# A change to a kernel

A Trainium2 kernel in Tile. Each change is traced through the code before it is run; then its result is given, and at the end why.

## The inputs

The reference program's inputs, by name, type and shape:

~~~text
L0_attn_resid: float32 [4, 512, 512]
L0_attn_Wq: float32 [512, 512]
L0_attn_Wk: float32 [512, 128]
L0_attn_Wv: float32 [512, 128]
L0_attn_Wo: float32 [512, 512]
L0_ffn_W_gate: float32 [1376, 512]
L0_ffn_W_up: float32 [1376, 512]
L0_ffn_W_down: float32 [512, 1376]
~~~

## The kernel

This version passes the check below.

~~~python
import math
from collections import deque
from contextlib import ExitStack
import numpy as np
import concourse.bass as bass
import concourse.tile as tile
from concourse import mybir
from concourse.bass import ts
from concourse.masks import make_identity
from concourse._compat import with_exitstack
F32 = mybir.dt.float32
AF = mybir.ActivationFunctionType
ALU = mybir.AluOpType
PSUM = bass.MemoryType.PSUM
B, T, D = 4, 512, 512
NH, NKV, DH = 32, 8, 16
FF = 1376
P = 128
NT = T // P
NK = D // P
NF = (FF + P - 1) // P
EPS = 1e-5
MASKED = -1e30
BIG = 3.0e38
HEAD_ROWS = np.array(
    [
        (4 * (4 * t + r) + 2 * u + hf) * DH + d
        for t in range(2)
        for u in range(2)
        for r in range(4)
        for hf in range(2)
        for d in range(DH)
    ]
)
KEY_ROWS = np.array([(4 * t + r) * DH + d for r in range(4) for t in range(2) for d in range(DH)])
ROTATE = [16 * hf + (d + 8) % 16 for hf in range(2) for d in range(DH)]
SWAP = [(d + 16) % 32 for d in range(32)]
GROUPS = [(b, m, hf) for b in range(B) for m in range(4) for hf in range(2)]
def rope_table():
    f = np.float32
    idx = np.arange(0, DH, 2, dtype=f) / f(DH)
    freq = f(1.0 / (2.0 * math.pi)) * np.power(f(500000.0), -idx)
    factor, lo, hi, length = f(32.0), f(1.0), f(4.0), f(1024.0)
    scaled = np.where(freq < lo / length, freq / factor, freq)
    smooth = np.clip((length * freq - lo) / (hi - lo), f(0.0), f(1.0))
    mixed = (f(1.0) - smooth) * (freq / factor) + smooth * freq
    freq = np.where((freq >= lo / length) & (freq <= hi / length), mixed, scaled).astype(f)
    phase = f(2.0 * math.pi) * np.arange(T, dtype=f)[None, :] * freq[:, None]
    cos, sin = np.cos(phase), np.sin(phase)
    row = np.arange(P)
    d = row % DH
    sign = np.where(d < DH // 2, -1.0, 1.0).astype(f)[:, None]
    first = (row % 32 < DH).astype(f)[:, None]
    ones = [(row % 32 == at).astype(f)[:, None] for at in (16, 0)]
    return np.concatenate([cos[d % 8], sin[d % 8] * sign, first, f(1.0) - first, *ones], axis=1).astype(f)
@with_exitstack
def preln_block_kernel(
    ctx: ExitStack,
    tc: tile.TileContext,
    x: bass.AP,
    wq: bass.AP,
    wk: bass.AP,
    wv: bass.AP,
    wo: bass.AP,
    wg: bass.AP,
    wu: bass.AP,
    wd: bass.AP,
    rope: bass.AP,
    out: bass.AP,
):
    nc = tc.nc
    const = ctx.enter_context(tc.tile_pool(name="const", bufs=1))
    work = ctx.enter_context(tc.tile_pool(name="work", bufs=1))
    small = ctx.enter_context(tc.tile_pool(name="small", bufs=4))
    ps_sc = ctx.enter_context(tc.tile_pool(name="ps_sc", bufs=1, space=PSUM))
    ps_av = ctx.enter_context(tc.tile_pool(name="ps_av", bufs=1, space=PSUM))
    ps_mm = ctx.enter_context(tc.tile_pool(name="ps_mm", bufs=3, space=PSUM))
    dram = ctx.enter_context(tc.tile_pool(name="dram", bufs=1, space=bass.MemoryType.DRAM))
    ctx.enter_context(tc.manual_schedule())
    ident = const.tile([P, P], F32, name="ident")
    make_identity(nc, ident)
    neghalf = const.tile([P, 1], F32, name="neghalf")
    nc.gpsimd.memset(neghalf, -0.5)
    mask = const.tile([P, T], F32, name="mask")
    nc.gpsimd.memset(mask, 0.0)
    nc.gpsimd.affine_select(
        out=mask[:, T - P :],
        in_=mask[:, T - P :],
        compare_op=ALU.is_ge,
        fill=MASKED,
        base=0,
        pattern=[[-1, P]],
        channel_multiplier=1,
    )
    shared = const.tile([P, 3, 2, NK, P], F32, name="shared")
    flat = shared.rearrange("p a b k m -> p (a b k m)")
    wq_sb = flat[:, : NK * D].rearrange("p (k m) -> p k m", k=NK)
    wk_sb, wv_sb = shared[:, 2, 0, :, :], shared[:, 2, 1, :, :]
    wo_sb = const.tile([P, NK, D], F32, name="wo_sb")
    wd_sb = const.tile([P, NF, D], F32, name="wd_sb")
    rope_sb = const.tile([P, 2 * T + 4], F32, name="rope_sb")
    cos, sin = rope_sb[:, 0:T], rope_sb[:, T : 2 * T]
    first, second, one16, one0 = (rope_sb[:, 2 * T + n : 2 * T + n + 1] for n in range(4))
    halves = (first, second)
    low = [const.tile([P, 32], F32, name=f"low{n}") for n in range(3)]
    lowest = [dram.tile([P, 32], F32, name=f"lowest{n}") for n in range(2)]
    homes = [const.tile([P, NF, T], F32, name=f"home{n}") for n in range(3)] + [wd_sb]
    spill = dram.tile([P, NF, T], F32, name="spill")
    def values(n):
        return homes[n][:, 8:11, :].rearrange("p a c -> p (a c)").rearrange("p (j g d) -> p j g d", j=NT, g=NKV)
    cx = [const.tile([P, T], F32, name=f"cx{m}") for m in range(4)]
    e0 = const.tile([P, 4, T], F32, name="e0")
    e1 = const.tile([P, 4, T], F32, name="e1")
    e2 = const.tile([P, 4, 2 * P], F32, name="e2")
    xnTs = [const.tile([P, NK, T], F32, name=f"xnT{n}") for n in range(2)]
    xnT_of = {0: xnTs[0], 1: homes[3][:, :NK, :], 2: xnTs[0], 3: xnTs[1]}
    flip = [dram.tile([D, T], F32, name=f"flip{n}") for n in range(2)]
    pairs = [ps_sc.tile([P, 2, T], F32, name=f"sc{n}") for n in range(2)]
    plain, less = pairs
    av = ps_av.tile([P, T], F32, name="av")
    def load_w(t, src):
        nc.sync.dma_start(out=t, in_=src.rearrange("(k p) m -> p k m", p=P))
    full = deque()
    thin = [True]
    def emptied(n):
        for _ in range(n):
            for _, step in full.popleft():
                step()
    def bank():
        emptied(max(len(full) - 1, 0))
        return ps_mm.tile([P, T], F32, tag="mm", name="mm")
    xr = {}
    def load_xr(b, i):
        t = work.tile([P, D], F32, tag="xr", name="xr", bufs=6)
        nc.sync.dma_start(out=t, in_=x[b, ts(i, P), :])
        xr[b, i] = t
    def statistics(src):
        st = small.tile([P, 6], F32, tag="st", name="st")
        mv = small.tile([P, 2], F32, tag="mv", name="mv")
        rstd = small.tile([P, 1], F32, tag="rstd", name="rstd")
        nc.vector.bn_stats(st, src)
        nc.vector.bn_aggr(mv, st)
        nc.vector.tensor_scalar(rstd, mv[:, 1:2], EPS, None, ALU.add)
        nc.gpsimd.tensor_tensor(rstd, rstd, neghalf, ALU.pow)
        return src, mv, rstd
    def normalised(dst, found, by_act=False):
        src, mv, rstd = found
        if by_act:
            shift = mv[:, 1:2]
            nc.vector.tensor_scalar(shift, mv[:, 0:1], rstd, -1.0, ALU.mult, ALU.mult)
            nc.scalar.activation(dst, src, AF.Identity, bias=shift, scale=rstd)
        else:
            nc.vector.tensor_scalar(dst, src, mv[:, 0:1], rstd, ALU.subtract, ALU.mult)
    aside, later, later_act = deque(), deque(), deque()
    soon = deque()
    def do(queue, n=1):
        for _ in range(min(n, len(queue))):
            queue.popleft()[1]()
    def odd_steps(us, banks=True):
        for n in range(len(soon)):
            left, step = soon.popleft()
            if left > 0:
                soon.append((left - 1, step))
            else:
                aside.appendleft(step)
        while True:
            queue = (unread and later) or aside or (banks and full and full[0]) or later
            if not queue:
                return
            us -= queue[0][0]
            if us < -0.15:
                return
            do(queue)
            if full and not full[0]:
                full.popleft()
    narrow = [False]
    def product_of(out, lhsT, rhs, start, stop):
        if not narrow[0]:
            nc.tensor.matmul(out, lhsT=lhsT, rhs=rhs, start=start, stop=stop)
            return
        for c in range(0, out.shape[0], 32):
            nc.tensor.matmul(out[c : c + 32], lhsT=lhsT[:, c : c + 32], rhs=rhs, start=start, stop=stop)
    def transposed(xn, i, xnT):
        pt = bank()
        for k in range(NK):
            nc.tensor.transpose(pt[:, ts(k, P)], xn[:, ts(k, P)], ident)
        src = pt.rearrange("p (k q) -> p k q", k=NK)
        if i % 2 and not thin[0]:
            nc.vector.tensor_copy(xnT[:, :, ts(i, P)], src)
        else:
            nc.scalar.copy(xnT[:, :, ts(i, P)], src)
    def flipped(xn, i, n, dst, last=NT - 1):
        t = work.tile([P, D], F32, tag="g", name="xt", bufs=2)
        nc.vector.transpose(t, xn)
        turned = flip[n].rearrange("(c d) (i r s) -> i r d c s", d=32, r=4, s=32)
        for r in range(4):
            rows = t[32 * r : 32 * r + 32, :]
            nc.sync.dma_start(out=turned[i, r], in_=rows.rearrange("d (c s) -> d c s", s=32))
        for a in [i - 1, i] if i == last else [i - 1] if i > 0 else []:
            nc.sync.dma_start(out=dst[:, :, ts(a, P)], in_=flip[n].rearrange("(k p) t -> p k t", p=P)[:, :, ts(a, P)])
    def portions(products, finish, n=2):
        made = {}
        def part(a):
            if a == 0:
                made["ps"] = bank()
            for step in products[len(products) * a // n : len(products) * (a + 1) // n]:
                step(made["ps"])
            if a == n - 1:
                full.append(deque(finish(made["ps"])))
                if not thin[0]:
                    emptied(len(full))
        return [lambda a=a: part(a) for a in range(n)]
    def projected(w, m, xnT, finish):
        def product(ps, k, at):
            product_of(ps[:, at], w[:, k, ts(m, P)], xnT[:, k, at], k == 0, k == NK - 1)
        steps = [lambda ps, k=k, h=h: product(ps, k, ts(h, 2 * P)) for h in range(2) for k in range(NK)]
        return [(0.43, step) for step in portions(steps, finish, 8)]
    def rotated(ps, dst, engine=nc.gpsimd):
        rot = work.tile([P, T], F32, tag="rot", name="rot", bufs=4)
        def sines():
            nc.vector.stream_shuffle(rot, ps, ROTATE)
            engine.tensor_tensor(rot, rot, sin, ALU.mult)
        def cosines():
            nc.vector.tensor_tensor(dst, ps, cos, ALU.mult)
            engine.tensor_tensor(dst, dst, rot, ALU.add)
        return [(0.73, sines), (0.69, cosines)]
    def both_steps(measure, norm, flip, tiles=range(NT), norm_us=0.6, flip_us=0.75):
        for i in tiles:
            yield 1.05, lambda i=i: measure(i)
            for a in [i - 1, i] if i == NT - 1 else [i - 1] if i > 0 else []:
                yield norm_us, lambda a=a: norm(a)
                yield flip_us, lambda a=a: flip(a)
    def both_steps_apart(measure, norm, flip, flip_us):
        steps = {"m": (1.05, measure), "n": (0.2, norm), "f": (flip_us, flip)}
        for kind, i in ("m0", "m1", "n0", "m2", "f0", "n1", "m3", "f1", "n2", "n3", "f2", "f3"):
            cost, step = steps[kind]
            yield cost, lambda step=step, i=int(i): step(i)
    def projections(b, n, early=False):
        home, xa, found, xn, ready = homes[n], {}, {}, {}, []
        xnT = xnT_of[b]
        def load(i):
            if early:
                xa[i] = xr[b, i]
            else:
                xa[i] = work.tile([P, D], F32, tag="xa", name="xa", bufs=4)
                nc.sync.dma_start(out=xa[i], in_=x[b, ts(i, P), :])
        def measure(i):
            found[i] = statistics(xa[i])
        def norm(i):
            xn[i] = work.tile([P, D], F32, tag="xa", name="xa", bufs=4) if early else xa[i]
            normalised(xn[i], found[i], by_act=b > 1)
        def flip(i):
            if b % 2:
                flipped(xn[i], i, 1, xnT)
            ready.append(i)
        def keys():
            def finish(ps):
                kr = work.tile([P, T], F32, tag="rot", name="kr", bufs=4)
                def spread():
                    ks = work.tile([P, T], F32, tag="rot", name="ks", bufs=4)
                    nc.vector.stream_shuffle(ks, kr, SWAP)
                    for t, hf, src in ((0, 0, kr), (1, 1, kr), (0, 1, ks), (1, 0, ks)):
                        nc.gpsimd.tensor_scalar(
                            home[:, 4 + 2 * t + hf, :], src, halves[hf], (one16, one0)[hf], ALU.mult, ALU.add
                        )
                last = spread if early else lambda: soon.append((1, (0.75, spread)))
                return [*rotated(ps, kr, nc.vector if early else nc.gpsimd), (0.0, last)]
            return projected(wk_sb, 0, xnT, finish)
        def vals():
            def product(ps, i, k):
                product_of(ps[:, ts(i, P)], xnT[:, k, ts(i, P)], wv_sb[:, k, :], k == 0, k == NK - 1)
            def finish(ps):
                def copy():
                    nc.scalar.copy(
                        values(n)[:, :, :, DH : 2 * DH].rearrange("p i g d -> p (i g) d"),
                        ps.rearrange("p (a d) -> p a d", d=DH),
                    )
                return [(0.0, copy)]
            steps = [lambda ps, i=i, k=k: product(ps, i, k) for i in range(NT) for k in range(NK)]
            return [(0.45, step) for step in portions(steps, finish, 8)]
        def queries(m):
            engine = nc.vector if early and m == 0 else nc.gpsimd
            return projected(wq_sb, m, xnT, lambda ps: rotated(ps, home[:, m, :], engine))
        def begin():
            for i in range(NT):
                load(i)
            if b > 1:
                aside.extend(both_steps_apart(measure, norm, flip, 0.75 if b % 2 else 0.0))
            else:
                aside.extend(both_steps(measure, norm, flip, flip_us=0.75 if b % 2 else 0.0))
        def tail(i):
            while i not in ready:
                do(aside)
            if b % 2 == 0:
                transposed(xn[i], i, xnT)
        turned = [(0.0 if b % 2 else 0.45, lambda i=i: tail(i)) for i in range(NT)]
        rest = [*keys(), *queries(0), *vals()]
        for m in range(1, 4):
            rest += queries(m)
        return (0.0, begin), turned, rest
    def attended(b, by_pe=()):
        found, xn, ready = {}, {}, []
        def measure(i):
            found[i] = statistics(xr[b, i])
        def norm(i):
            xn[i] = work.tile([P, D], F32, tag="xa", name="xn", bufs=4)
            normalised(xn[i], found[i])
        def flip(i):
            if i not in by_pe:
                flipped(xn[i], i, b % 2, xnTs[0], last=NT - 1 - len(by_pe))
            ready.append(i)
        def outp(i):
            def product(ps, m):
                do(later, len(later))
                product_of(ps, cx[m][:, ts(i, P)], wo_sb[:, m, :], m == 0, m == 3)
            def finish(ps):
                def add():
                    nc.vector.tensor_tensor(xr[b, i], ps, xr[b, i], ALU.add)
                    aside.extend(both_steps(measure, norm, flip, [i]))
                return [(0.69, add)]
            return [(1.72, step) for step in portions([lambda ps, m=m: product(ps, m) for m in range(4)], finish)]
        def tail():
            while NT - 1 not in ready:
                do(aside)
            for i in by_pe:
                transposed(xn[i], i, xnTs[0])
        def begin():
            if (b, 0) not in xr:
                for i in range(NT):
                    load_xr(b, i)
        first = [(0.0, begin), *(step for i in range(NT) for step in outp(i))]
        return first, [(0.45 * len(by_pe), tail)]
    wgu = {}
    def load_f(c):
        if c >= B * NF or c in wgu:
            return
        f = c % NF
        n = min(P, FF - f * P)
        t = shared[:, (c + 2) % 3, :, :, :]
        for a, w in enumerate((wg, wu)):
            load_w(t[:, a, :, :n], w[:, f * P : f * P + n])
        wgu[c] = t
    def hidden(b, n):
        gs = {}
        def half(f, a):
            c = b * NF + f
            m = min(P, FF - f * P)
            def product(ps, k):
                if a == 0 and k == 0:
                    load_f(c + 2)
                product_of(ps[:m, :], wgu[c][:, a, k, :m], xnTs[0][:, k, :], k == 0, k == NK - 1)
            def finish(ps):
                return [(0.69, lambda: gated(ps))]
            def gated(ps):
                if a == 0:
                    gs[f] = work.tile([P, T], F32, tag="g", name="g", bufs=2)
                    nc.scalar.activation(gs[f][:m, :], ps[:m, :], AF.Tanh, scale=0.5)
                    nc.vector.scalar_tensor_tensor(gs[f][:m, :], gs[f][:m, :], 1.0, ps[:m, :], ALU.add, ALU.mult)
                else:
                    nc.vector.tensor_tensor(homes[n][:m, f, :], ps[:m, :], gs[f][:m, :], ALU.mult)
            return [(1.72, step) for step in portions([lambda ps, k=k: product(ps, k) for k in range(NK)], finish)]
        return [step for f in range(NF) for a in range(2) for step in half(f, a)]
    def down(b, n, tiles=range(NT)):
        py = {}
        def part(i, lo, hi):
            if lo == 0:
                py[i] = bank()
            for f in range(lo, hi):
                m = min(P, FF - f * P)
                product_of(py[i], homes[n][:m, f, ts(i, P)], wd_sb[:m, f, :], f == 0, f == NF - 1)
            if hi == NF:
                nc.vector.scalar_tensor_tensor(xr[b, i], py[i], 0.5, xr[b, i], ALU.mult, ALU.add)
                nc.sync.dma_start(out=out[b, ts(i, P), :], in_=xr[b, i])
        for i in tiles:
            for lo, hi in ((0, 2), (2, 4), (4, 6), (6, 8), (8, NF)):
                yield 0.858 * (hi - lo), lambda i=i, lo=lo, hi=hi: part(i, lo, hi)
    qa = {}
    def masked(g):
        if g >= len(GROUPS):
            return
        b, m, hf = GROUPS[g]
        qa[g] = work.tile([P, T], F32, tag="qa", name="qa", bufs=3)
        nc.gpsimd.tensor_scalar(qa[g], homes[HOME[b]][:, m, :], halves[hf], 1.0, ALU.mult, ALU.mult)
    def keys_of(g):
        b, m, hf = GROUPS[g]
        return homes[HOME[b]][:, 4 + 2 * (m // 2) + hf, :]
    def rows_of(r):
        return slice(32 * r, 32 * r + 32)
    def plain_score(g, r, i, dst):
        k = keys_of(g)[rows_of(r), : P * (i + 1)]
        nc.tensor.matmul(dst, lhsT=qa[g][rows_of(r), ts(i, P)], rhs=k, start=True, stop=True)
    def less_score(g, r, j, dst):
        k = keys_of(g)[rows_of(r), ts(j, P)]
        nc.tensor.matmul(dst, lhsT=k, rhs=qa[g][rows_of(r), P * j :], start=True, stop=True)
    def both_scores(h, g, visit):
        for c, i, j, heads in visit:
            for r in heads:
                if h < len(GROUPS):
                    plain_score(h, r, i, plain[:, r % 2, c : c + P * (i + 1)])
                else:
                    less_score(g, r, j, plain[:, r % 2, c : c + T - P * j])
            for r in (2, 3) if heads[0] == 0 else (0, 1):
                less_score(g, r, j, less[:, r % 2, c : c + T - P * j])
    def greatest(g, r, i, src):
        n = P * (i + 1)
        junk = work.tile([P, T], F32, tag="junk", name="junk")
        nc.vector.tensor_tensor_reduce(
            out=junk[:, :n],
            in0=src,
            in1=mask[:, T - n :],
            scale=-1.0,
            scalar=BIG,
            op0=ALU.add,
            op1=ALU.min,
            accum_out=low[g % 3][:, NT * r + i : NT * r + i + 1],
        )
    def all_greatest(h, visit):
        if h < len(GROUPS):
            for c, i, j, heads in visit:
                for r in heads:
                    greatest(h, r, i, plain[:, r % 2, c : c + P * (i + 1)])
    def last_visit(h, g):
        for r in range(4):
            less_score(g, r, 2, pairs[r // 2][:, r % 2, : 2 * P])
        for r in range(4):
            if h < len(GROUPS):
                plain_score(h, r, 1, pairs[r // 2][:, r % 2, 2 * P :])
        for n in (0, 1):
            heads = slice(2 * n, 2 * n + 2)
            exponentials(e2[:, heads, :], pairs[n][:, :, : 2 * P])
            causal(e2, 0, heads)
        masked(g + 3)
        if h < len(GROUPS):
            for r in range(4):
                greatest(h, r, 1, pairs[r // 2][:, r % 2, 2 * P :])
    def turned_round(g):
        if g >= len(GROUPS):
            return
        t = small.tile([P, 32], F32, tag="turned", name="turned", bufs=2)
        nc.vector.transpose(t, low[g % 3])
        nc.sync.dma_start(out=lowest[g % 2], in_=t)
    def laid_out(g):
        if g >= len(GROUPS):
            return
        rows = qa[g].rearrange("(r s) (i a q) -> r s i a q", r=4, i=NT, a=4)[:, 16 * (1 - GROUPS[g][2])]
        src = lowest[g % 2].rearrange("(a u r i) q -> u i r a q", a=4, u=2, r=4)[0]
        for i in range(NT):
            nc.sync.dma_start(out=rows[:, i], in_=src[i])
    def exponentials(dst, src):
        nc.scalar.activation(dst, src, AF.Exp, scale=1.0 / math.sqrt(DH))
    def causal(e, c, heads=slice(0, 4)):
        nc.gpsimd.affine_select(
            out=e[:, heads, c : c + P],
            in_=e[:, heads, c : c + P],
            compare_op=ALU.is_ge,
            fill=0.0,
            base=0,
            pattern=[[0, heads.stop - heads.start], [1, P]],
            channel_multiplier=-1,
        )
    us = {}
    unread = []
    def averages(g):
        b, m, hf = GROUPS[g]
        v = values(HOME[b])
        while unread:
            do(later)
        for j, e, c in ((0, e0, 0), (1, e1, 0), (3, e1, 3 * P), (2, e2, 0)):
            n = T - P * j
            for r in range(4):
                nc.tensor.matmul(
                    av[32 * r : 32 * r + 32, P * j :],
                    lhsT=v[:, j, 4 * (m // 2) + r, DH * (1 - hf) : DH * (3 - hf)],
                    rhs=e[:, r, c : c + n],
                    start=j == 0,
                    stop=j == 2,
                )
        def low_half():
            us[m] = work.tile([P, T], F32, tag="us", name="us", bufs=2)
            nc.scalar.mul(cx[m], av, first)
            nc.scalar.mul(us[m], av, second)
        def high_half():
            nc.vector.scalar_tensor_tensor(cx[m], av, second, cx[m], ALU.mult, ALU.add)
        def high_sums():
            unread.clear()
            nc.vector.scalar_tensor_tensor(us[m], av, first, us[m], ALU.mult, ALU.add)
        def inverse():
            turned = work.tile([P, T], F32, tag="inv", name="inv", bufs=2)
            nc.vector.transpose(turned, us[m])
            us[m, "t"] = turned.rearrange("p (c h s) -> p c h s", h=2, s=DH)
            us[m, "r"] = small.tile([P, T // 32, 2], F32, tag="inverse", name="inverse", bufs=2)
            for h in range(2):
                nc.vector.reciprocal(us[m, "r"][:, :, h : h + 1], us[m, "t"][:, :, 1 - h, 0:1])
        def copies():
            nc.vector.tensor_copy(us[m, "t"], us[m, "r"].unsqueeze(3).broadcast_to([P, T // 32, 2, DH]))
        def scaled():
            nc.vector.transpose(us[m], us[m, "t"].rearrange("p c h s -> p (c h s)"))
            nc.gpsimd.tensor_tensor(cx[m], cx[m], us[m], ALU.mult)
        if hf == 0:
            later_act.append((0.0, low_half))
        else:
            unread.append(m)
            later.extend(((0.75, high_half), (0.75, high_sums), (1.1, inverse), (0.5, copies), (0.75, scaled)))
    HOME = {0: 0, 1: 1, 2: 2, 3: 1}
    def load_columns(t, src, lo, hi):
        nc.sync.dma_start(out=t[:, :, lo:hi], in_=src[:, lo:hi].rearrange("(k p) m -> p k m", p=P))
    for i in range(NT):
        load_xr(0, i)
    nc.gpsimd.memset(values(0), 1.0)
    for t in low:
        nc.gpsimd.memset(t, 0.0)
    load_w(wk_sb, wk)
    nc.sync.dma_start(out=rope_sb, in_=rope)
    load_columns(wq_sb, wq, 0, P)
    (begin1, turned1, rest1), (begin2, turned2, rest2), (begin3, turned3, rest3) = (
        projections(b, b) for b in range(1, B)
    )
    begin, turned, start = projections(0, 0, early=True)
    begin[1]()
    do(aside, len(aside))
    begin1[1]()
    load_w(wv_sb, wv)
    load_columns(wq_sb, wq, P, D)
    load_w(wo_sb, wo)
    thin[0] = False
    for cost, step in turned:
        step()
    for cost, step in start[:4]:
        step()
    do(aside, 6)
    for cost, step in start[4:16]:
        step()
    masked(0)
    masked(1)
    do(aside, 3)
    for cost, step in start[16:28]:
        step()
    low_heads, high_heads = (0, 1), (2, 3)
    visits = (
        ((0, 3, 0, low_heads),),
        ((0, 3, 0, high_heads),),
        ((0, 2, 1, low_heads), (3 * P, 0, 3, low_heads)),
        ((0, 2, 1, high_heads), (3 * P, 0, 3, high_heads)),
    )
    def fill(steps, upto, done):
        while steps and done + steps[0][0] / 2 <= upto:
            cost, step = steps.popleft()
            step()
            done += cost
            if not thin[0]:
                do(aside, 2)
        return done
    thin[0] = True
    opening = deque([*start[28:], *turned1, begin2, *rest1[:16]])
    each = sum(cost for cost, _ in opening) / 6
    done = 0.0
    for h in range(2):
        for n, entries in enumerate((((0, 3),), ((0, 2), (3 * P, 0)), ((0, 1),))):
            for c, i in entries:
                for r in range(4):
                    plain_score(h, r, i, pairs[r // 2][:, r % 2, c : c + P * (i + 1)])
            for r in range(4):
                for c, i in entries:
                    greatest(h, r, i, pairs[r // 2][:, r % 2, c : c + P * (i + 1)])
            if n == 2:
                turned_round(h)
            odd_steps((1.5, 1.0, 2.7 - h)[n])
            if h == 0:
                nc.gpsimd.memset(values(n + 1), 1.0)
            done = fill(opening, each * (3 * h + n + 1), done)
        if h == 0:
            laid_out(0)
            masked(2)
    for cost, step in opening:
        step()
    def slot(b, steps):
        steps = deque(steps)
        total = sum(cost for cost, _ in steps)
        done, part = 0.0, 0.0
        groups = range(8 * b, 8 * b + 8)
        thin[0] = b == 0
        narrow[0] = True
        def gap(n):
            nonlocal done, part
            part += total * ((0.2, 0.225, 0.2875, 0.2875)[n] if thin[0] else 0.2) / 8
            done = fill(steps, part, done)
        for g in groups:
            h = g + 2
            laid_out(g + 1)
            for n, visit in enumerate(visits):
                e = (e0, e0, e1, e1)[n]
                if h < len(GROUPS):
                    both_scores(h, g, visit)
                    exponentials(e[:, slice(0, 2) if n % 2 else slice(2, 4), :], less)
                elif n % 2 == 0:
                    both_scores(h, g, visit)
                    exponentials(e[:, 2:4, :], less)
                    exponentials(e[:, 0:2, :], plain)
                if n == 1:
                    causal(e0, 0)
                if n == 3:
                    causal(e1, 0)
                    causal(e1, 3 * P)
                all_greatest(h, visit)
                if n == 2:
                    do(later_act)
                odd_steps((1.3, 0.95, 0.95, 1.05)[n] if thin[0] else 2.3, n < 3)
                gap(n)
            last_visit(h, g)
            turned_round(h)
            averages(g)
            odd_steps(1.4)
            if not thin[0]:
                gap(4)
        thin[0] = narrow[0] = False
        emptied(len(full))
        if b == B - 1:
            do(later, len(later))
        for cost, step in steps:
            step()
    def after(step):
        return 0.0, step
    def woven(before, others, behind):
        return [*others[:4], *before, *others[4:-1], *behind, others[-1]]
    def spilled():
        nc.scalar.dma_start(out=spill, in_=homes[3])
    def load_down():
        whole = FF // P
        load_w(wd_sb[:, :whole, :], wd[: whole * P, :])
        nc.sync.dma_start(out=wd_sb[: FF - whole * P, whole, :], in_=wd[whole * P :, :])
    def restored():
        nc.scalar.dma_start(out=homes[1], in_=spill)
    turns = [step for pair in zip(turned2, *[iter(rest1[-8:])] * 2) for step in pair]
    slot(0, [*rest1[16:-8], *turns, begin3, *rest2, *turned3, *rest3[:-24]])
    before, behind = attended(0, by_pe=(2, 3))
    tiles = list(down(0, 0))
    cut = len(tiles) // 2
    layer = hidden(0, 0)
    slot(
        1,
        [
            before[0],
            *rest3[-24:-12],
            *before[1:],
            after(lambda: load_f(0)),
            *rest3[-12:-1],
            *behind,
            rest3[-1],
            after(lambda: load_f(1)),
            *layer[:4],
            after(spilled),
            *layer[4:20],
            after(load_down),
            *layer[20:],
            *tiles[:cut],
        ],
    )
    before, behind = attended(1)
    tiles, others = list(down(1, 0)), tiles[cut:]
    slot(2, [after(restored), *woven(before, others, behind), *hidden(1, 0), *tiles[:cut]])
    before, behind = attended(2)
    tiles, others = list(down(2, 2)), tiles[cut:]
    cut -= 4
    slot(3, [*woven(before, others, behind), *hidden(2, 2), *tiles[:cut]])
    before, behind = attended(3)
    for cost, step in [*woven(before, tiles[cut:], behind), *hidden(3, 0), *down(3, 0)]:
        step()
        do(aside, 2)
def kernel(**inputs):
    import concourse.bacc as _bacc
    from concourse.bass_utils import run_bass_kernel_spmd as _run
    a = {name: np.asarray(v) for name, v in inputs.items()}
    arrays = {
        "x": a["L0_attn_resid"],
        "wq": a["L0_attn_Wq"][:, HEAD_ROWS],
        "wk": a["L0_attn_Wk"][:, KEY_ROWS],
        "wv": a["L0_attn_Wv"],
        "wo": a["L0_attn_Wo"][HEAD_ROWS, :],
        "wg": a["L0_ffn_W_gate"].T,
        "wu": a["L0_ffn_W_up"].T,
        "wd": a["L0_ffn_W_down"].T,
        "rope": rope_table(),
    }
    nc = _bacc.Bacc("TRN2", target_bir_lowering=False, num_devices=1)
    sent, args = {}, []
    for name, v in arrays.items():
        v = np.ascontiguousarray(v)
        sent[f"in_{name}"] = v
        args.append(nc.dram_tensor(f"in_{name}", v.shape, mybir.dt.from_np(v.dtype), kind="ExternalInput").ap())
    args.append(nc.dram_tensor("out_0", (B, T, D), F32, kind="ExternalOutput").ap())
    with tile.TileContext(nc) as tc:
        preln_block_kernel(tc, *args)
    r = _run(nc, [sent], core_ids=[0])
    return r.results[0]["out_0"]
~~~

## The check

Each version is built for the chip and then run in the instruction-level simulator with its race detector on. The run must end, and the outputs must be finite and agree with the reference within bounds. A version can fail by a data race, a semaphore race, a deadlock, NaN or inf, wrong values, a read of memory that it has not written, or a refusal by the build. The simulator fills memory that was never written with NaN and refuses most reads of bytes that still belong to an earlier tile. Tile gives a tile its slot at its first write; tiles of one tag take their slots in the order in which the code first writes them, while other ready work may be reordered; a deadlock over slots is found when the kernel is built. The race detector takes semaphore waits and drains, with what follows from them, as order. Queue order serves between TensorE's matmuls and transposes, except in the row-tile case below; on another engine it does not order a compute instruction's write after an earlier compute instruction's read, whatever the distance. It also counts as data races, when nothing orders them, two engines on one PSUM bank and 32-partition quadrant, reads included; two matmuls from different row tiles of one tiling mode into one bank and quadrant; and two Pool instructions in which different Q7 cores both read or both write the same 16 partitions, the cores being counted from each operand's start partition. A wait on an engine's compute instruction covers its earlier compute instructions. Most reads of SBUF or PSUM bytes last written under another tensor's name are refused, padding included.

## Change 1, to the kernel above

~~~diff
--- before.py
+++ after.py
@@ -215,14 +215,22 @@
             product_of(ps[:, at], w[:, k, ts(m, P)], xnT[:, k, at], k == 0, k == NK - 1)
         steps = [lambda ps, k=k, h=h: product(ps, k, ts(h, 2 * P)) for h in range(2) for k in range(NK)]
         return [(0.43, step) for step in portions(steps, finish, 8)]
+    held = deque()
+    holding = [False]
+    def release():
+        holding[0] = False
+        while held:
+            held.popleft()()
     def rotated(ps, dst, engine=nc.gpsimd):
         rot = work.tile([P, T], F32, tag="rot", name="rot", bufs=4)
+        def put(step):
+            held.append(step) if holding[0] and engine is nc.gpsimd else step()
         def sines():
             nc.vector.stream_shuffle(rot, ps, ROTATE)
-            engine.tensor_tensor(rot, rot, sin, ALU.mult)
+            put(lambda: engine.tensor_tensor(rot, rot, sin, ALU.mult))
         def cosines():
             nc.vector.tensor_tensor(dst, ps, cos, ALU.mult)
-            engine.tensor_tensor(dst, dst, rot, ALU.add)
+            put(lambda: engine.tensor_tensor(dst, dst, rot, ALU.add))
         return [(0.73, sines), (0.69, cosines)]
     def both_steps(measure, norm, flip, tiles=range(NT), norm_us=0.6, flip_us=0.75):
         for i in tiles:
@@ -257,6 +265,7 @@
             def finish(ps):
                 kr = work.tile([P, T], F32, tag="rot", name="kr", bufs=4)
                 def spread():
+                    release()
                     ks = work.tile([P, T], F32, tag="rot", name="ks", bufs=4)
                     nc.vector.stream_shuffle(ks, kr, SWAP)
                     for t, hf, src in ((0, 0, kr), (1, 1, kr), (0, 1, ks), (1, 0, ks)):
@@ -387,11 +396,27 @@
     def rows_of(r):
         return slice(32 * r, 32 * r + 32)
     def plain_score(g, r, i, dst):
-        k = keys_of(g)[rows_of(r), : P * (i + 1)]
-        nc.tensor.matmul(dst, lhsT=qa[g][rows_of(r), ts(i, P)], rhs=k, start=True, stop=True)
+        n = P * (i + 1)
+        for c in (64, 0):
+            q = P * i + c
+            m = n if c else n - 64
+            nc.tensor.matmul(
+                dst[c : c + 64, :m],
+                lhsT=qa[g][rows_of(r), q : q + 64],
+                rhs=keys_of(g)[rows_of(r), :m],
+                start=True,
+                stop=True,
+            )
     def less_score(g, r, j, dst):
-        k = keys_of(g)[rows_of(r), ts(j, P)]
-        nc.tensor.matmul(dst, lhsT=k, rhs=qa[g][rows_of(r), P * j :], start=True, stop=True)
+        for c in (0, 64):
+            k = P * j + c
+            nc.tensor.matmul(
+                dst[c : c + 64, c:],
+                lhsT=keys_of(g)[rows_of(r), k : k + 64],
+                rhs=qa[g][rows_of(r), k:],
+                start=True,
+                stop=True,
+            )
     def both_scores(h, g, visit):
         for c, i, j, heads in visit:
             for r in heads:
@@ -429,6 +454,7 @@
             heads = slice(2 * n, 2 * n + 2)
             exponentials(e2[:, heads, :], pairs[n][:, :, : 2 * P])
             causal(e2, 0, heads)
+        release()
         masked(g + 3)
         if h < len(GROUPS):
             for r in range(4):
@@ -582,7 +608,7 @@
         narrow[0] = True
         def gap(n):
             nonlocal done, part
-            part += total * ((0.2, 0.225, 0.2875, 0.2875)[n] if thin[0] else 0.2) / 8
+            part += total * ((0.2, 0.225, 0.2875, 0.2875) if thin[0] else (0.19, 0.19, 0.22, 0.22, 0.18))[n] / 8
             done = fill(steps, part, done)
         for g in groups:
             h = g + 2
@@ -604,6 +630,7 @@
                 all_greatest(h, visit)
                 if n == 2:
                     do(later_act)
+                holding[0] = n == 3
                 odd_steps((1.3, 0.95, 0.95, 1.05)[n] if thin[0] else 2.3, n < 3)
                 gap(n)
             last_visit(h, g)
~~~

### Trace

1. The diff, hunk by hunk.
- Hunk 1: `held`, `holding`, `release()`. In `rotated`, the two Pool `tensor_tensor` calls go through `put`. Touches tag `rot` (4 slots) and the home tiles.
- Hunk 2: `spread` in `keys` calls `release()` first.
- Hunk 3: `plain_score` becomes two matmuls of 64 output partitions, the lower half with 64 fewer columns. `less_score` becomes two matmuls, the second starting at column 64. Touches the PSUM tiles `plain` and `less`, `qa` and the key planes.
- Hunk 4: `release()` in `last_visit` ahead of `masked(g + 3)`.
- Hunk 5: new shares in `gap`, with a fifth entry for slots that are not thin.
- Hunk 6: `holding[0] = n == 3` ahead of `odd_steps`.

2. Hunk 1: can a held step be overtaken? During n == 3 a `sines` step issues `stream_shuffle(rot, ps, ROTATE)` at once and stores the multiply. A later `cosines` issues `dst = ps * cos` on VectorE and stores the add. `held` is a FIFO popped from the left, so the multiply by `sin` still comes ahead of the add that reads `rot`. If the hold starts between the two steps, the multiply was issued directly and only the add is stored, which also keeps the order. Tile derives its dependencies from this trace order. With `engine is nc.vector`, nothing is stored.

3. Who reads `dst` or `kr` while an add is held? `kr` is read by `spread`, whose first line is now `release()`. The query planes in `home` are read by `masked`. Inside a slot, `masked(g + 3)` follows the `release()` of hunk 4. Between n == 3 and that line come `gap(3)` and the scores of `last_visit`, which read `qa` made earlier and key planes written by `spread`. No reader of a half-finished plane is found.

4. Could tag `rot` deadlock with four slots? A held multiply and add keep one `rot` alive. A fifth first write would need the release of any one of the four, so for a deadlock the last readers of all four would have to come later in the trace. Projections cost 8 × 0.43 for one full bank, and one n == 3 window fills roughly 0.22 or 0.2875 of an eighth of the slot total, plus an `odd_steps` of 1.05 or 2.3 µs. That gives a few finished projections at most. `spread` itself releases ahead of allocating `ks`. The count stays small, so this suspicion remains weak.

5. Hunk 5: `gap(4)` is called only under `if not thin[0]`, where the tuple has five entries. Under `thin[0]` n runs from 0 to 3 over four entries. No index error, and the shares sum to 1.0 in both.

6. Hunk 3, operands of `plain_score`. For i = 3, n = 512. The pass c = 64 has q = 448, m = 512, output `dst[64:128, :512]`, stationary `qa` columns 448:512. The pass c = 0 has q = 384, m = 448, output `dst[0:64, :448]`. Both start partitions, 64 and 0, are column tile positions. N is at most 512 fp32, one bank. Both halves use the same 32-row group r, and their quadrants are disjoint (2, 3 and 0, 1). By the Trainium skill (PSUM page), `start` clears has_written bits over the bank and the quadrants written, so neither half disturbs the other. Each half is a single matmul, with no accumulation to lose.

7. What is no longer written? `dst[0:64, 448:512]` for i = 3. Mathematically these scores are masked: query 384 + p with p < 64 against key 448 and up. The question is who reads those bytes and what they hold. `greatest` gets `src = plain[:, ..., c : c + P * (i + 1)]`, all 128 partitions and all n columns, and computes `in0 = src` plus `mask[:, T - n :]`, followed by a min. The instruction still reads the unwritten rectangle. The mask is added, not selected, so it neither avoids the read nor repairs a NaN.

8. Is the rectangle written by anything ahead of the first such read? The first use of `pairs` is in the opening loop, h = 0, n = 0, entries `((0, 3),)`:
`plain_score(0, r, 3, pairs[r // 2][:, r % 2, 0:512])` for r = 0..3, then `greatest(0, r, 3, pairs[r // 2][:, r % 2, 0:512])`.
Earlier steps (`turned`, `start`, `masked`) put their matmuls and transposes into `bank()`, from pool `ps_mm`, tag "mm". The memsets present are on `neghalf`, `mask`, `values`, `low`. None names `sc0` or `sc1`, and the diff adds none. Each pair is two 2 KiB banks, and each r has its own bank. In every one, partitions 0..63, columns 448..511, have had no write when `greatest` runs. Hence 64 × 64 words per head are read while never written.

9. Could a later write land in time? n = 1 writes (0, 2): rows 0:64 to column 320, and (384, 0): n = 128, rows 0:64 to columns 384..447. n = 2 writes (0, 1), to column 192. The first full cover of rows 0:64 at 448..511 is `less_score` with j = 0, c = 0, in slot 0. This is all after the opening's `greatest`, and the data dependency puts `greatest` only behind the partial writes. On every schedule the read meets unwritten bytes.

10. `less_score`, briefly. For j = 0: c = 0 writes `dst[0:64, 0:512]`, c = 64 writes `dst[64:128, 64:512]`. `exponentials(e[...], less)` reads `[64:128, 0:64]` too. There the opening's `plain_score` did write rows 64:128 over 0:512 of `less` under the same tile name, so the bytes are stale but finite, and `causal` replaces the result with 0.0 since key > query. The same holds for j = 3 at column 384: rows 64..127, columns 384..447 hold older scores. `plain` in the closing groups has been filled as well. This half of the hunk stands up.

11. Row-tile conflicts: heads still map to banks by `r // 2` and `r % 2`, or by `r % 2` within `plain` or `less`. No two different r share a bank between evacuations, so the split adds no pair of row tiles in one bank and quadrant.

12. Weighing. The holding mechanism keeps its order, and the slot count of `rot` is a slight risk. The certain fault comes at the first `greatest` of the kernel: VectorE reads `pairs[0][0:64, 0, 448:512]`, which nothing has written. NaN could be the visible effect, since memory starts as NaN, but the cause met first is the read of unwritten PSUM. The forecast is a failure by that read.

Verdict before the run: it reads memory that it has not written, or goes out of bounds (chance of passing: 4 in 100).

### Result

The version read memory that it had not written, or went out of bounds.

~~~text
RuntimeError: Attempt to read data for psum tensor sc0_113 (id: 1) accessed memory that's partially uninitialized
~~~

## Trying a fix

Steps 7 and 8 found it. `sc0` in `sc0_113` is `pairs[0]`, and the partially uninitialized part is partitions 0..63, columns 448..511, read by the opening's `greatest`. `pairs[1]` has the same hole. Both tiles need one finite fill; VectorE can write PSUM, Pool cannot.

~~~diff
--- before.py
+++ after.py
@@ -534,4 +534,6 @@
         load_xr(0, i)
     nc.gpsimd.memset(values(0), 1.0)
+    for t in pairs:
+        nc.vector.memset(t, 0.0)
     for t in low:
         nc.gpsimd.memset(t, 0.0)
~~~

The fill covers both banks of each pair ahead of any score. The skipped corners then hold zeros or older scores, which `mask` or `causal` removes, and every score matmul has `start=True`, so nothing adds to the fill. Tile orders the memsets before the matmuls. The remaining risks are held Pool steps and the shifted `gap` shares: `spilled` comes 6.88 cost units after the last query step, more than one n == 3 share of about 3.3, so a pass is likely. Chance of passing: 88 in 100.

The patched version passed the check.

The run confirms that the fill removes the refused read and that no second fault showed. The patch cures the fault and keeps every hunk; it was not run on a chip. It fills more than needed: only `[0:64, :, 448:512]` of each pair lacked a write before its first read. The first scores of each pair now wait for its memset.

## Why change 1 failed

Rule, from the check: a read of PSUM bytes that were never written is refused. Before the change, one matmul of 128 rows and n columns wrote exactly what `greatest` read.

Chip, not run: the Trainium skill's PSUM page says PSUM keeps what an earlier kernel left. Without the fill, ordinary finite leftovers do no harm under `mask`; a NaN, or a value near 1e30 or above, would not be masked reliably.

The trace in hindsight. Steps 7 and 8 decided it.

Step 9 is false for the tensor in the message: "The first full cover of rows 0:64 at 448..511 is `less_score` with j = 0, c = 0, in slot 0". That write goes to `less`, which is `sc1`. In `plain`, without the fill, the rectangle stays unwritten until the closing groups, first at g = 30 (h = 32) in slot 3. The finding is unaffected.

Step 3 names only `masked` as reader of the query planes. `spilled` also reads `homes[3]`, and it contains no `release()`; it is safe. In slot 1 `thin[0]` is false, so the last query step issues its rotation itself, and one n == 3 share is bound enough. The four hidden steps ahead of `spilled` cost 6.88, more than the n == 2 and n == 3 shares together, about 6.6. If the last query step runs in `gap(3)`, a `last_visit` therefore comes between; if it runs in another gap, it issues the rotation unheld.

Step 4 bounded the live `rot` slots by estimate, not by a count. The patched version leaves the held steps as they were and passed, so there is no slot deadlock.

To carry over. When a matmul is split and trimmed to skip masked scores, check every full-width reader of that PSUM tile from its first use: an additive mask still reads the skipped rectangle, so some earlier write under the same tile name must have filled it.
